# Graph transformer layer: edge softmax attention, gated skip and layer norm

A Trainium2 kernel in raw Bass, and a series of changes to it. Each change is traced through the code, then its result is given.

The kernel first projects the nodes into key, value and query tables in DRAM, then walks 392 groups of 512 edges in 196 pairs. Pool gathers key and value rows, SP loads edge features and query windows, PE forms projections and windowed sums, DVE computes logits and running maxima, and ACT computes exponentials and stores sums. Each store writes 127 rows of `sum_tab`, while a window's first row goes to `first_tab` and is merged afterwards. DVE tests whether the edge order allows this grouped path; a general path, which zeroes all of `sum_tab` itself, stands beside it. Explicit semaphore counts order the reuse of buffers, and a final phase normalises and writes the nodes.

## The inputs

The reference program's inputs, by name, type and shape:

~~~text
x: float32 [12500, 128]
src: int32 [200000]
dst: int32 [200000]
edge_attr_128: float32 [200000, 128]
L0_gnn_Wq: float32 [128, 128]
L0_gnn_bq: float32 [128]
L0_gnn_Wk: float32 [128, 128]
L0_gnn_bk: float32 [128]
L0_gnn_Wv: float32 [128, 128]
L0_gnn_bv: float32 [128]
L0_gnn_We: float32 [128, 128]
L0_gnn_Wskip: float32 [128, 128]
L0_gnn_bskip: float32 [128]
L0_gnn_Wbeta: float32 [384, 1]
L0_gnn_ln_gamma: float32 [128]
L0_gnn_ln_beta: float32 [128]
~~~

## The kernel

This version passes the check below. Parts that the changes do not touch are left out, as marked.

~~~python
from contextlib import ExitStack
import concourse.bass as bass
from concourse import mybir
F32 = mybir.dt.float32
BF16 = mybir.dt.bfloat16
I32 = mybir.dt.int32
ALU = mybir.AluOpType
ACT = mybir.ActivationFunctionType
AX_X = mybir.AxisListType.X
RMAX = bass.bass_isa.ReduceOp.max
P = 128
H = 8
D = 16
C = H * D
N_NODES = 12500
N_EDGES = 200000
TILES_G = 4
EDGES_G = TILES_G * P
TILES_Q = 2 * TILES_G
PAIRS = 2 * -(-N_EDGES // (4 * EDGES_G))
GROUPS = 2 * PAIRS
TILES = GROUPS * TILES_G
EDGES = TILES * P
BLOCKS = 99
ROWS = BLOCKS * P
OUT_BLOCKS = 98
AC = C + H
PAIR = TILES_Q * P
FP = PAIRS // 2
FK = GROUPS // FP
LAG = 4
EPS = 1e-5
RANGE = 60.0
BIG = 1e30
TB = 3
TSLOTS = 3
FB = 7
ROUND = 4
KVQ_DMAS = 6
W_DMAS = 6
ZERO_DMAS = 11
ZERO_W = BLOCKS * AC // ZERO_DMAS
def build(nc, xT, x, eaT, srcT, dstT, dst, edgeT, w, out):
    ctx = ExitStack()
    with ctx:
        def sb(name, shape, dt=F32):
            return ctx.enter_context(nc.sbuf_tensor(name, shape, dt))
        def ps(name, shape):
            return ctx.enter_context(nc.psum_tensor(name, shape, F32))
        def sem(name):
            return ctx.enter_context(nc.semaphore(name))
        kv_tab = nc.dram_tensor("kv_tab", (ROWS, 2 * C), F32).ap()
        q_tab = nc.dram_tensor("q_tab", (ROWS, C), F32).ap()
        sum_tab = nc.dram_tensor("sum_tab", (ROWS, AC), F32).ap()
        first_tab = nc.dram_tensor("first_tab", (GROUPS, AC), F32).ap()
        max_tab = nc.dram_tensor("max_tab", (ROWS, H), F32).ap()
        rel_row = nc.dram_tensor("rel_row", (1, EDGES), BF16).ap()
        e_ps = [ps(f"e_ps{u}", [P, 512]) for u in range(2)]
        q_ps = [ps(f"q_ps{u}", [P, 512]) for u in range(2)]
        sum_ps = [ps(f"sum_ps{u}", [P, 512]) for u in range(2)]
        max_ps = ps("max_ps", [P, 512])
        neg_ps = ps("neg_ps", [P, 512])
        w_kvq = sb("w_kvq", [P, 3 * C])
        b_kvq = sb("b_kvq", [P, 3 * C])
        we = sb("we", [P, C])
        wskip = sb("wskip", [P, C + 1])
        skip_row = sb("skip_row", [1, C + 1])
        skip_junk = sb("skip_junk", [P, C])
        bskip = sb("bskip", [P, C])
        wbeta = sb("wbeta", [P, 3, C])
        w_out = sb("w_out", [P, C])
        w_skip = sb("w_skip", [P, C])
        gamma = sb("gamma", [P, C])
        beta_ln = sb("beta_ln", [P, C])
        ident = sb("ident", [P, P])
        ones_f = sb("ones_f", [1, P])
        iota_n = sb("iota_n", [P, P])
        iota_pn = sb("iota_pn", [P, P])
        part_id = sb("part_id", [P, 1])
        zeros = sb("zeros", [P, ZERO_W])
        xt_buf = sb("xt_buf", [P, TSLOTS, TB * P])
        tab_buf = sb("tab_buf", [P, TSLOTS, TB, 3 * C])
        src_all = sb("src_all", [P, TILES], I32)
        dst_all = sb("dst_all", [P, TILES], I32)
        neg_rel = sb("neg_rel", [P, TILES])
        first = sb("first", [1, GROUPS])
        first_b = sb("first_b", [P, GROUPS])
        rel_rows = sb("rel_rows", [PAIRS // 2, 2 * PAIR], BF16)
        bad = sb("bad", [P, 4])
        bad_all = sb("bad_all", [P, 1])
        flag = sb("flag", [P, 1], I32)
        lows = sb("lows", [P, PAIRS])
        spread = sb("spread", [P, 4])
        wide = sb("wide", [P, 1], I32)
        kv = sb("kv", [P, 4, TILES_G, 2 * C])
        ea = sb("ea", [P, 2, 2 * EDGES_G])
        row_b = sb("row_b", [P, 2, 2 * EDGES_G], BF16)
        q_win = sb("q_win", [P, 4, C])
        hot_ne = sb("hot_ne", [P, 4, EDGES_G])
        dist_en = sb("dist_en", [P, 2, TILES_G, P], BF16)
        hot_en = sb("hot_en", [P, 4, TILES_G, P])
        kve = sb("kve", [P, 4, TILES_G, 2, C])
        prod = sb("prod", [P, 2, EDGES_G])
        logit = sb("logit", [P, TILES * H])
        top = sb("top", [P, 2])
        neg_pair = sb("neg_pair", [1, 1])
        neg_max = sb("neg_max", [1, 2])
        used_b = sb("used_b", [P, PAIRS])
        neg_end = sb("neg_end", [P, 1])
        wv = sb("wv", [P, 4, TILES_G, AC])
        sums = sb("sums", [P, 4, AC])
        ends = sb("ends", [P, 2])
        edge_i = sb("edge_i", [FP, 3, FK], I32)
        edge_f = sb("edge_f", [FP, 3, FK])
        highs = sb("highs", [FP, FK])
        gaps = sb("gaps", [FP, FK])
        again = sb("again", [FP, FK])
        put_i = sb("put_i", [FP, FK], I32)
        pair_id = sb("pair_id", [FP, PAIRS])
        own = sb("own", [FP, 2, PAIRS])
        own_junk = sb("own_junk", [FP, 2, PAIRS])
        alike = sb("alike", [FP, FK, GROUPS])
        lower = sb("lower", [FP, FK, GROUPS])
        negs = sb("negs", [FP, 2 + FK])
        scales = sb("scales", [FP, 2 + FK])
        firsts = prod[0:FP, :, :].rearrange("p s e -> p (s e)")[:, 0:FK * AC].rearrange("p (k c) -> p k c", k=FK)
        base = kv[0:FP, 0, :, :].rearrange("p t c -> p (t c)")[:, 0:FK * AC].rearrange("p (k c) -> p k c", k=FK)
        g_kve = kve[:, 2, 0, :, :]
        g_kv = kv[:, 0, 0, :]
        g_q = kv[:, 0, 1, 0:C]
        g_ea = ea[:, 0, 0:P]
        g_prod = prod[:, 0, 0:C]
        g_dst = prod[:, 1, 0:P].bitcast(I32)
        g_dst_f = prod[:, 1, P:2 * P]
# ... lines 135 to 153 left out
        def part(*shape):
            size = 1
            for n in shape:
                size *= n
            view = logit[:, carve[0]:carve[0] + size]
            carve[0] += size
            if len(shape) == 1:
                return view
            names = ["a", "b", "c"][:len(shape)]
            return view.rearrange(f"p ({' '.join(names)}) -> p {' '.join(names)}", **dict(zip(names, shape)))
        n_sum = [part(FB, AC) for _ in range(2)]
        tab_flat = tab_buf[:, :, :, :].rearrange("p s b c -> p (s b c)")
        n_x = [tab_flat[:, k * FB * C:(k + 1) * FB * C].rearrange("p (b c) -> p b c", c=C) for k in range(2)]
# ... lines 167 to 194 left out
        tab_st = [sem(f"tab_st{s}") for s in range(TSLOTS)]
        zero_st = sem("zero_st")
        setup = sem("setup")
        first_mm = sem("first_mm")
        rel_st = sem("rel_st")
        bad_ok = sem("bad_ok")
        flag_ok = sem("flag_ok")
        low_ok = sem("low_ok")
        lows_ok = sem("lows_ok")
        wide_steps = sem("wide_steps")
        spread_ok = sem("spread_ok")
        wide_ok = sem("wide_ok")
        ea_ld = [sem(f"ea_ld{p}") for p in range(2)]
        row_ld = [sem(f"row_ld{p}") for p in range(2)]
        qw_ld = [sem(f"qw_ld{p}") for p in range(2)]
        kv_ld = [sem(f"kv_ld{s}") for s in range(4)]
        e_ok = sem("e_ok")
        q_ok = sem("q_ok")
        topT_ok = sem("topT_ok")
        maxb_ok = sem("maxb_ok")
        sum_ok = sem("sum_ok")
        hotne_ok = sem("hotne_ok")
        disten_ok = sem("disten_ok")
        negm_ok = sem("negm_ok")
        exp_ok = sem("exp_ok")
        sums_ok = sem("sums_ok")
        kve_ok = sem("kve_ok")
        prod_ok = sem("prod_ok")
        logit_ok = sem("logit_ok")
        top_ok = sem("top_ok")
        negp_ok = sem("negp_ok")
        max_ok = sem("max_ok")
        hoten_ok = sem("hoten_ok")
        wv_ok = sem("wv_ok")
        rows_st = [sem(f"rows_st{p}") for p in range(2)]
        load_free = sem("load_free")
        edge_ld = sem("edge_ld")
        gap_ok = sem("gap_ok")
        again_ok = sem("again_ok")
        put_ok = sem("put_ok")
        mask_ok = sem("mask_ok")
        lower_ok = sem("lower_ok")
        end_ok = sem("end_ok")
        negs_ok = sem("negs_ok")
# ... lines 239 to 299 left out
        G_OWN, G_EXP, G_WV, G_DVE = 4, 18, 20, 23
        batches = OUT_BLOCKS // FB
        @block.sync
        def _(sp):
# ... lines 304 to 307 left out
            def table_load(i, j):
                sp.dma_start(xt_buf[:, j, :], xT[:, bass.ds((i * TSLOTS + j) * (TB * P), TB * P)]
                             ).then_inc(xt_ld[j], 16)
            def table_store(i, j):
                sp.wait_ge(tab_ev, (i * TSLOTS + j + 1) * TB)
                rows = bass.ds((i * TSLOTS + j) * TB, TB)
                sp.dma_start(kv_rows[:, rows, :], tab_buf[:, j, :, 0:2 * C]).then_inc(tab_st[j], 16)
                sp.dma_start(q_rows[:, rows, :], tab_buf[:, j, :, 2 * C:3 * C]).then_inc(tab_st[j], 16)
# ... lines 316 to 341 left out
            def load_x(b, p):
                sp.dma_start(n_x[p], x_rows[:, bass.ds(b * FB, FB), :]).then_inc(x_ld[p], 16)
            def load_xt(b, p):
                sp.dma_start(n_xt[p], xT[:, bass.ds(b * (FB * P), FB * P)]).then_inc(nxt_ld[p], 16)
            def first_x():
                for p in range(2):
                    load_xt(p, p)
                    load_x(p, p)
            def window(g):
                return sp.value_load(dst_all[0:1, g * TILES_G:g * TILES_G + 1], min_val=0, max_val=N_NODES)
            def load_edges(q):
                if q >= 2:
                    sp.wait_ge(e_ok, 2 * q - 2)
                sp.dma_start(ea[:, q % 2, :], eaT[:, q * PAIR:(q + 1) * PAIR]).then_inc(ea_ld[q % 2], 16)
            def load_row(q):
                if q >= 2:
                    sp.wait_ge(hotne_ok, 2 * q - 2)
                sp.dma_start(row_b[:, q % 2, :], rel_row[:, q * PAIR:(q + 1) * PAIR].to_broadcast([P, PAIR])
                             ).then_inc(row_ld[q % 2], 16)
            def load_queries(q):
                nodes = [window(2 * q + u) for u in range(2)]
                if q >= 2:
                    sp.wait_ge(q_ok, 2 * q - 2)
                    sp.sem_inc(load_free, 1)
                for u in range(2):
                    sp.dma_start(q_win[:, 2 * (q % 2) + u, :], q_tab[bass.ds(nodes[u], P), :]
                                 ).then_inc(qw_ld[q % 2], 16)
            with sp.If(grouped):
                def zero_sums(first, end):
                    for k in range(first, end):
                        sp.dma_start(sum_zero[:, k * ZERO_W:(k + 1) * ZERO_W], zeros[:, :]).then_inc(zero_st, 16)
                for q in range(2):
                    load_edges(q)
                    load_row(q)
                    load_queries(q)
                sp.wait_ge(zeros_ok, 1)
                zero_sums(0, ZERO_DMAS // 2)
                load_row(2)
                for q in range(2, PAIRS):
                    load_edges(q)
                    if q == 2:
                        zero_sums(ZERO_DMAS // 2, ZERO_DMAS)
                    load_queries(q)
                    if q + 1 < PAIRS:
                        load_row(q + 1)
                first_x()
                for p in range(2):
                    sp.wait_ge(rows_st[p], 16 * (PAIRS // 2))
                sp.dma_start(firsts[:, :, :], first_tab.rearrange("(p k) c -> p k c", k=FK)).then_inc(firsts_ld, 16)
                sp.wait_ge(sums_st, 16 * GROUPS)
                sp.wait_ge(fix_st, 16 * FK)
            with sp.Else():
                first_x()
            sp.wait_ge(wide_ok, 1)
            general = sp.value_load(wide[0:1, 0:1], min_val=0, max_val=1)
            with sp.If(general):
                for k in range(ZERO_DMAS):
                    sp.dma_start(sum_zero[:, k * ZERO_W:(k + 1) * ZERO_W], zeros[:, :]).then_inc(g_init, 16)
                sp.wait_ge(g_low_ok, 1)
                sp.dma_start(max_tab.rearrange("(p j) h -> p (j h)", p=P), g_low).then_inc(g_init, 16)
                def tile_load(t):
                    sp.dma_start(g_ea, eaT[:, bass.ds(t * P, P)]).then_inc(g_ld, 16)
                    sp.dma_start(g_dst, dst_line[:, bass.ds(t * P, P)].to_broadcast([P, P])).then_inc(g_ld, 16)
                tile_load(0)
                with sp.Fori(1, TILES) as t:
                    for k in range(2):
                        sp.wait_ge(g_io[k], 16 * t)
                    tile_load(t)
                sp.wait_ge(g_init, 16 * (ZERO_DMAS + 1))
                for k in range(2):
                    sp.wait_ge(g_io[k], 16 * TILES)
            def load_sums(b, p):
                sp.dma_start(n_sum[p], sum_rows[:, bass.ds(b * FB, FB), :]).then_inc(n_ld[p], 16)
            def node_store(b, p):
                sp.wait_ge(norm_ok[1], b + 1)
                sp.dma_start(out_rows[:, bass.ds(b * FB, FB), :], n_res[p]).then_inc(n_out[p], 16)
# ... lines 418 to 448 left out
        def _(pool):
            pool.memset(zeros[:, :], 0.0).then_inc(zeros_ok, 1)
            pool.iota(iota_pn[:, :], [[-1, P]], base=0, channel_multiplier=1,
                      allow_small_or_imprecise_dtypes=True).then_inc(iota_ok, 1)
# ... lines 453 to 458 left out
            pool.wait_ge(setup, 9)
            pool.partition_all_reduce(bad_all[:, :], bad[:, 3:4], P, RMAX).then_inc(bad_ok, 1)
            pool.wait_ge(flag_ok, 1)
            grouped = pool.value_load(flag[0:1, 0:1], min_val=0, max_val=1)
            for j in range(TSLOTS):
                pool.wait_ge(tab_st[j], 32 * tab_rounds)
            def gather(q):
                par = q % 2
                for u in range(2):
                    s = 2 * par + u
                    if q >= 2:
                        pool.wait_ge(kve_ok, 2 * q + u - 3)
                    for t in range(TILES_G):
                        tile = (2 * q + u) * TILES_G + t
                        pool.indirect_dma_start(
                            out=kv[:, s, t, :], out_offset=None, in_=kv_tab[:, :],
                            in_offset=bass.IndirectOffsetOnAxis(ap=src_all[:, tile:tile + 1], axis=0),
                        ).then_inc(kv_ld[s], 16)
                for u in range(2):
                    pool.wait_ge(kv_ld[2 * par + u], 16 * TILES_G * (q // 2 + 1))
            with pool.If(grouped):
                pool.wait_ge(ix_ld, 16)
                for q in range(PAIRS):
                    gather(q)
                pool.wait_ge(sums_st, 16 * GROUPS)
                for k in range(FK):
                    pool.indirect_dma_start(
                        out=base[:, k, :], out_offset=None, in_=sum_tab[:, :],
                        in_offset=bass.IndirectOffsetOnAxis(ap=edge_i[:, 0, k:k + 1], axis=0),
                    ).then_inc(base_ld, 16)
                pool.wait_ge(put_ok, 1)
                pool.wait_ge(fix_ok, FK)
                for k in range(FK):
                    pool.indirect_dma_start(
                        out=sum_tab[:, :], out_offset=bass.IndirectOffsetOnAxis(ap=put_i[:, k:k + 1], axis=0),
                        in_=base[:, k, :], in_offset=None, bounds_check=ROWS - 1, oob_is_err=False,
                    ).then_inc(fix_st, 16)
            pool.wait_ge(wide_steps, 2)
# ... lines 497 to 499 left out
            with pool.If(general):
                def tile_rows(t):
# ... lines 502 to 505 left out
                    pool.sem_inc(g_go, 1)
                    for k, (to, table, col) in enumerate(((g_kv, kv_tab, 0), (g_q, q_tab, 1), (g_old, sum_tab, 1),
                                                          (g_old_max[:, :], max_tab, 1))):
                        pool.indirect_dma_start(
# ... lines 510 to 513 left out
                    pool.sem_inc(g_go, 1)
                    for k, (table, of) in enumerate(((sum_tab, g_new), (max_tab, g_max[:, :]))):
                        pool.indirect_dma_start(
                            out=table[:, :], out_offset=bass.IndirectOffsetOnAxis(ap=g_put[:, :], axis=0),
                            in_=of, in_offset=None, bounds_check=ROWS - 1, oob_is_err=False,
                        ).then_inc(g_io[k], 16)
                pool.wait_ge(ix_ld, 16)
                pool.wait_ge(g_init, 16 * (ZERO_DMAS + 1))
                tile_rows(0)
                with pool.Fori(1, TILES) as t:
# ... lines 524 to 529 left out
            def deviation(b, p, k):
                pool.wait_ge(mv_ok[k], b + 1)
                pool.sem_inc(power_ok, 1)
                pool.tensor_scalar(n_var[:, p, k, :], n_mv[:, p, k, :, 1], EPS, None, ALU.add).then_inc(var_ok[k], 1)
                pool.wait_ge(var_ok[k], b + 1)
                pool.tensor_tensor(n_inv[:, p, k, :], n_var[:, p, k, :], power[:, :], ALU.pow).then_inc(inv_ok[k], 1)
            def difference(b, p):
                pool.wait_ge(skip_ok, b + 1)
                pool.wait_ge(att_ok, b + 1)
                pool.tensor_tensor(n_skip[p][:, :, 0:C], n_skip[p][:, :, 0:C], n_att[p], ALU.subtract
                                   ).then_inc(diff_ok, 1)
            def scale(b, p):
                pool.wait_ge(norm_ok[0], b + 1)
                pool.tensor_tensor(n_att[p], n_att[p], gamma[:, :].unsqueeze(1).to_broadcast([P, FB, C]), ALU.mult
                                   ).then_inc(gamma_ok, 1)
            def centre(b, p):
                pool.wait_ge(gamma_ok, b + 1)
                pool.tensor_tensor(n_att[p], n_att[p], beta_ln[:, :].unsqueeze(1).to_broadcast([P, FB, C]), ALU.add
                                   ).then_inc(beta_ok, 1)
            def node_step(b, p, before=2, after=True):
                if before:
                    scale(b - 1, 1 - p)
                if before == 2:
                    deviation(b - 2, p, 1)
                if before:
                    centre(b - 1, 1 - p)
                deviation(b, p, 0)
                if after:
                    difference(b + 1, 1 - p)
# ... lines 559 to 571 left out
        def _(pe):
            pe.wait_ge(w_ok, 1)
            def table_step(i, j, reuse):
                pe.wait_ge(xt_ld[j], 16 * (i + 1))
                for b in range(TB):
                    if reuse:
                        pe.wait_ge(tab_ev, (i * TSLOTS + j - 1) * TB + b + 1)
                    pe.matmul(tab_banks[b][:, 0:3 * C], xt_buf[:, j, b * P:(b + 1) * P], w_kvq[:, :],
                              start=True, stop=True).then_inc(tab_mm, 1)
            for j in range(TSLOTS):
                table_step(0, j, j > 0)
            pe.wait_ge(setup, 2)
            pe.matmul(max_ps[:, 0:GROUPS], ones_f[:, :], first[:, :], start=True, stop=True).then_inc(first_mm, 1)
            with pe.Fori(1, tab_rounds) as i:
                for j in range(TSLOTS):
# ... lines 587 to 613 left out
            def top_row(q, par, first_use=False):
                pe.wait_ge(top_ok, q + 1)
                if not first_use:
                    pe.wait_ge(negp_ok, q)
                pe.transpose(max_ps[0:1, 0:P], top[:, par:par + 1], ident[:, :]).then_inc(topT_ok, 1)
            def max_spread(q, par, copied):
                pe.wait_ge(max_ok, q + 2)
                if copied is not None:
                    pe.wait_ge(negm_ok, copied)
                pe.matmul(neg_ps[:, 0:1], ones_f[:, :], neg_max[:, par:par + 1], start=True, stop=True
                          ).then_inc(maxb_ok, 1)
# ... lines 625 to 649 left out
            with pe.If(grouped):
# ... lines 651 to 671 left out
                max_spread(PAIRS - 1, 1, PAIRS - LAG + 1)
                pe.wait_ge(mask_ok, 2 * FK + 2)
                pe.wait_ge(sums_ok, GROUPS)
                pe.wait_ge(firsts_ok, 2)
# ... lines 676 to 682 left out
            with pe.If(general):
                with pe.Fori(0, TILES) as t:
# ... lines 685 to 691 left out
                    pe.wait_ge(g_dve, G_DVE * t + G_WV)
                    pe.matmul(sum_ps[0][:, 0:AC], g_same, g_wv, start=True, stop=True).then_inc(g_pe, 1)
            pe.wait_ge(wskip_ok, 2)
            def skip_project(b, p, i, reuse):
                pe.wait_ge(nxt_ld[p], 16 * (i + 1))
                if reuse:
                    pe.wait_ge(skip_ok, b)
                for k in range(FB):
                    to = skip_banks[k // 3][:, (k % 3) * (C + 1):(k % 3 + 1) * (C + 1)]
                    pe.matmul(to, n_xt[p][:, k * P:(k + 1) * P], wskip[:, :], start=True, stop=False)
                    mm = pe.matmul(to, ones_f[:, :], skip_row[:, :], start=False, stop=True)
                mm.then_inc(n_mm, 1)
# ... lines 704 to 709 left out
        def _(act):
# ... lines 711 to 714 left out
            def edge_distance(q, u, first_use=False):
                g = 2 * q + u
                if not first_use:
                    act.wait_ge(hoten_ok, g - 1)
                for t in range(TILES_G):
                    last = act.activation(dist_en[:, u, t, :], iota_n[:, :], ACT.Abs,
                                          bias=neg_rel[:, bass.ds(g * TILES_G + t, 1)])
                last.then_inc(disten_ok, 1)
            def edge_one_hot(q, par, u, reuse):
                g = 2 * q + u
                act.wait_ge(disten_ok, g + 1)
                if reuse:
                    act.wait_ge(sum_ok, g - 3)
                act.activation(hot_en[:, 2 * par + u, :, :], dist_en[:, u, :, :], ACT.Relu, bias=1.0, scale=-1.0
                               ).then_inc(hoten_ok, 1)
            def maximum_out(m, cols):
                act.wait_ge(maxb_ok, m + 1)
                act.copy(used_b[:, cols], neg_ps[:, 0:1]).then_inc(negm_ok, 1)
            def weights(q, par, copies, reuse=True):
                act.wait_ge(negm_ok, copies)
                act.wait_ge(logit_ok, 2 * q + 2)
                if reuse:
                    act.wait_ge(sum_ok, 2 * q - 2)
                act.activation(wv[:, 2 * par:2 * par + 2, :, C:AC].rearrange("p a t h -> p (a t) h"),
                               logit[:, bass.ds(q * (TILES_Q * H), TILES_Q * H)].rearrange("p (t h) -> p t h", h=H),
                               ACT.Exp, bias=used_b[:, bass.ds(q, 1)]).then_inc(exp_ok, 1)
            def sums_out(q, par, u, i=None):
                g = 2 * q + u
                act.wait_ge(sum_ok, g + 1)
                if i is not None:
                    act.wait_ge(sums_st, 16 * (g - 3))
                    act.wait_ge(rows_st[par], 16 * i)
                act.copy(sums[:, 2 * par + u, :], sum_ps[u][:, 0:AC]).then_inc(sums_ok, 1)
            def store(q, par, u, first_use=False):
                g = 2 * q + u
                w0 = act.value_load(dst_all[0:1, bass.ds(g * TILES_G, 1)], min_val=0, max_val=N_NODES)
                act.wait_ge(sums_ok, g + 1)
                if first_use and u == 0:
                    act.wait_ge(zero_st, 16 * ZERO_DMAS)
                else:
                    act.wait_ge(sums_st, 16 * g)
                act.dma_start(later_rows[bass.ds(w0, P - 1), :], sums[1:P, 2 * par + u, :]).then_inc(sums_st, 16)
                if u == 1:
                    act.dma_start(first_tab[bass.ds(2 * q, 2), :].rearrange("(one u) c -> one u c", one=1),
                                  sums[0:1, 2 * par:2 * par + 2, :]).then_inc(rows_st[par], 16)
            def step(q, par, i, first=None):
                stores = first is None or first >= 2
                if stores:
                    for u in range(2):
                        sums_out(q - 2, par, u, i - 1 if first is None else None)
                if first is None:
                    maximum_out(q - LAG, bass.ds(q, 1))
                edge_distance(q, 0, first == 0)
                edge_one_hot(q, par, 0, first is None or first >= 2)
                edge_distance(q, 1, first == 0)
                if stores:
                    store(q - 2, par, 0, first == 2)
                if first == 0:
                    act.wait_ge(maxb_ok, 1)
                    act.copy(used_b[:, 0:LAG], neg_ps[:, 0:1].to_broadcast([P, LAG])).then_inc(negm_ok, 1)
                weights(q, par, q - LAG + 2 if first is None else 1, first is None or first >= 2)
                edge_one_hot(q, par, 1, first is None or first >= 2)
                if stores:
                    store(q - 2, par, 1)
            with act.If(grouped):
# ... lines 780 to 790 left out
                act.wait_ge(maxb_ok, PAIRS - LAG + 1)
                act.copy(neg_end[:, :], neg_ps[:, 0:1]).then_inc(end_ok, 1)
                act.wait_ge(end_ok, 1)
                act.wait_ge(negs_ok, 3)
                act.activation(scales[:, :], negs[:, :], ACT.Exp, scale=-1.0, bias=neg_end[0:FP, :]).then_inc(scales_ok, 1)
            act.wait_ge(wide_ok, 1)
            general = act.value_load(wide[0:1, 0:1], min_val=0, max_val=1)
# ... lines 798 to 801 left out
            def skip_out(b, p, reuse=True):
                act.wait_ge(n_mm, b + 1)
                if reuse:
                    act.wait_ge(mix_ok, b - 1)
                for k in range(0, FB, 3):
                    n = min(3, FB - k)
                    last = act.copy(n_skip[p][:, k:k + n, :],
                                    skip_banks[k // 3][:, 0:n * (C + 1)].rearrange("p (k c) -> p k c", c=C + 1))
                last.then_inc(skip_ok, 1)
            def gate_exp(b, p):
                act.wait_ge(total_ok, b + 1)
                act.activation(n_gate[:, p, 2, :], n_gate[:, p, 1, :], ACT.Exp, scale=-1.0).then_inc(gexp_ok, 1)
            def twice_x(p, i):
                act.wait_ge(x_ld[p], 16 * (i + 1))
                act.mul(n_x[p], n_x[p], 2.0).then_inc(twice_ok, 1)
            def norm(b, p, k, rows):
                act.wait_ge(off_ok[k], b + 1)
                for j in range(FB):
                    last = act.activation(rows[p][:, j, :], rows[p][:, j, :], ACT.Identity,
                                          bias=n_off[:, p, k, j:j + 1], scale=n_inv[:, p, k, j:j + 1])
                last.then_inc(norm_ok[k], 1)
            def node_step(b, p, i, before=True, reuse=True, after=True):
                if before:
                    norm(b - 2, p, 1, n_res)
                if after:
                    skip_out(b + 1, 1 - p, reuse)
                norm(b, p, 0, n_att)
                if after:
                    gate_exp(b + 1, 1 - p)
                twice_x(p, i)
# ... lines 832 to 843 left out
        def _(dve):
# ... lines 845 to 852 left out
            def table_round(i, reuse=True):
                for j in range(TSLOTS):
                    if reuse:
                        dve.wait_ge(tab_st[j], 32 * i)
                    for b in range(TB):
                        dve.wait_ge(tab_mm, (i * TSLOTS + j) * TB + b + 1)
                        dve.tensor_tensor(tab_buf[:, j, b, :], tab_banks[b][:, 0:3 * C], b_kvq[:, :],
                                          ALU.add).then_inc(tab_ev, 1)
            table_round(0, False)
            dve.wait_ge(dst_ld, 32)
            dve.tensor_copy(first[:, :], dst_all[0:1, 0:TILES:TILES_G]).then_inc(setup, 1)
            dve.tensor_copy(dst_rows_f, dst_rows).then_inc(setup, 1)
            dve.tensor_copy(neg_rel[:, :], dst_all[:, :]).then_inc(setup, 1)
            table_round(1)
            dve.wait_ge(first_mm, 1)
            dve.tensor_copy(first_b[:, :], max_ps[:, 0:GROUPS]).then_inc(setup, 1)
            dve.wait_ge(setup, 4)
            rows4 = dst_rows_f.rearrange("p (g e) -> p g e", e=EDGES_G)
            dve.tensor_tensor(rel_rows[:, :].rearrange("p (g e) -> p g e", e=EDGES_G), rows4,
                              rows4[:, :, 0:1].to_broadcast([PAIRS // 2, 4, EDGES_G]),
                              ALU.subtract).then_inc(row_cast, 1)
            table_round(2)
            rel3 = neg_rel[:, :].rearrange("p (g t) -> p g t", t=TILES_G)
            dve.tensor_tensor(rel3, first_b[:, :].unsqueeze(2).to_broadcast([P, GROUPS, TILES_G]), rel3,
                              ALU.subtract).then_inc(setup, 1)
            dve.memset(bad[:, 2:3], -1.0).then_inc(setup, 1)
            dve.tensor_reduce(highs[:, :], dst_rows_f.rearrange("p (g e) -> p g e", e=EDGES_G), AX_X, ALU.max
                              ).then_inc(setup, 1)
            dve.wait_ge(edge_ld, 16)
            dve.tensor_copy(edge_f[:, :, :], edge_i[:, :, :]).then_inc(gap_ok, 1)
            table_round(3)
            dve.wait_ge(setup, 7)
            dve.tensor_reduce(bad[:, 0:1], neg_rel[:, :], AX_X, ALU.max).then_inc(low_ok, 1)
            dve.wait_ge(gap_ok, 1)
            dve.tensor_tensor(gaps[:, :], highs[:, :], edge_f[:, 1, :], ALU.subtract).then_inc(gap_ok, 1)
            dve.tensor_tensor(again[:, :], edge_f[:, 2, :], edge_f[:, 0, :], ALU.is_equal).then_inc(again_ok, 1)
            table_round(4)
            dve.wait_ge(gap_ok, 2)
            dve.tensor_reduce(bad[0:FP, 2:3], gaps[:, :], AX_X, ALU.max).then_inc(low_ok, 1)
            dve.wait_ge(again_ok, 1)
            dve.scalar_tensor_tensor(put_i[:, :], again[:, :], float(ROWS), edge_f[:, 0, :], ALU.mult, ALU.add
                                     ).then_inc(put_ok, 1)
            dve.tensor_reduce(bad[:, 1:2], neg_rel[:, :], AX_X, ALU.min, negate=True).then_inc(low_ok, 1)
            dve.wait_ge(low_ok, 3)
            dve.tensor_scalar(bad[:, 1:2], bad[:, 1:2], float(1 - P), None, ALU.add).then_inc(setup, 1)
            dve.wait_ge(setup, 8)
            dve.tensor_reduce(bad[:, 3:4], bad[:, 0:3], AX_X, ALU.max).then_inc(setup, 1)
            with dve.Fori(5, tab_rounds) as i:
                table_round(i)
            dve.wait_ge(bad_ok, 1)
            dve.tensor_scalar(flag[:, :], bad_all[:, :], 0.0, None, ALU.is_le).then_inc(flag_ok, 1)
            dve.wait_ge(flag_ok, 1)
            grouped = dve.value_load(flag[0:1, 0:1], min_val=0, max_val=1)
            def keys_values(q, par, u, i, reuse):
                g = 2 * q + u
                s = 2 * par + u
                dve.wait_ge(kv_ld[s], 16 * TILES_G * (i + 1))
                dve.wait_ge(e_ok, g + 1)
                if reuse:
                    dve.wait_ge(wv_ok, g - 3)
                e4 = e_ps[u][:, :].rearrange("p (t c) -> p t c", c=C).unsqueeze(2)
                dve.tensor_tensor(kve[:, s, :, :, :], kv[:, s, :, :].rearrange("p t (a c) -> p t a c", a=2),
                                  e4.to_broadcast([P, TILES_G, 2, C]), ALU.add).then_inc(kve_ok, 1)
            def products(q, par, u, first_use):
                g = 2 * q + u
                s = 2 * par + u
                dve.wait_ge(q_ok, g + 1)
                dve.wait_ge(kve_ok, g + 1)
                if not (first_use and par == 0):
                    dve.wait_ge(logit_ok, g - 1)
                dve.tensor_tensor(prod[:, u, :].rearrange("p (t c) -> p t c", c=C),
                                  q_ps[u][:, :].rearrange("p (t c) -> p t c", c=C),
                                  kve[:, s, :, 0, :], ALU.mult).then_inc(prod_ok, 1)
            def logits(q, par, u):
                g = 2 * q + u
                dve.wait_ge(prod_ok, g + 1)
                dve.tensor_reduce(logit[:, bass.ds(g * (TILES_G * H), TILES_G * H)],
                                  prod[:, u, :].rearrange("p (h d) -> p h d", d=D), AX_X, ALU.add).then_inc(logit_ok, 1)
            def pair_top(q, par, reuse=True):
                dve.wait_ge(logit_ok, 2 * q + 2)
                if reuse:
                    dve.wait_ge(topT_ok, q - 1)
                dve.tensor_reduce(top[:, par:par + 1], logit[:, bass.ds(q * (TILES_Q * H), TILES_Q * H)], AX_X,
                                  ALU.max).then_inc(top_ok, 1)
                dve.tensor_reduce(lows[:, bass.ds(q, 1)], logit[:, bass.ds(q * (TILES_Q * H), TILES_Q * H)], AX_X,
                                  ALU.min, negate=True).then_inc(lows_ok, 1)
            def pair_max(q, par, spread):
                dve.wait_ge(topT_ok, q + 1)
                dve.wait_ge(max_ok, q + 1)
                dve.tensor_reduce(neg_pair[:, :], max_ps[0:1, 0:P], AX_X, ALU.max, negate=True).then_inc(negp_ok, 1)
                dve.wait_ge(negp_ok, q + 1)
                if spread is not None:
                    dve.wait_ge(maxb_ok, spread)
                dve.tensor_tensor(neg_max[:, par:par + 1], neg_max[:, 1 - par:2 - par], neg_pair[:, :],
                                  ALU.min).then_inc(max_ok, 1)
# ... lines 948 to 957 left out
            def node_one_hot(q, par, u, i, reuse=True):
                g = 2 * q + u
                if u == 0:
                    dve.wait_ge(row_ld[par], 16 * (i + 1))
                if reuse:
                    dve.wait_ge(q_ok, g - 3)
                dve.tensor_scalar(hot_ne[:, 2 * par + u, :], row_b[:, par, u * EDGES_G:(u + 1) * EDGES_G],
                                  part_id[:, :], None, ALU.is_equal).then_inc(hotne_ok, 1)
            def step(q, par, i, first=None, ahead=True):
                reuse = first is None or first >= 2
                for u in range(2):
# ... lines 969 to 983 left out
            with dve.If(grouped):
# ... lines 985 to 992 left out
                for c in range(2):
                    dve.tensor_scalar(own[:, c, :], pair_id[:, :], float(c), None, ALU.is_equal).then_inc(mask_ok, 1)
                for q in range(ROUND):
                    step(q, q % 2, q // 2, q)
# ... lines 997 to 1002 left out
                pair_max(PAIRS - 1, 1, PAIRS - LAG)
                dve.wait_ge(mask_ok, 2 * FK + 2)
                dve.wait_ge(negm_ok, PAIRS - LAG + 1)
                by_pair = lower[:, :, :].rearrange("p k (j u) -> p k j u", u=2)
                dve.tensor_tensor(by_pair, by_pair, used_b[0:FP, :].unsqueeze(1).unsqueeze(3).to_broadcast(
                    [FP, FK, PAIRS, 2]), ALU.add).then_inc(lower_ok, 1)
                for c in range(2):
                    dve.tensor_tensor_reduce(own_junk[:, c, :], own[:, c, :], used_b[0:FP, :], 1.0, 0.0, ALU.mult, ALU.add,
                                             negs[:, c:c + 1]).then_inc(negs_ok, 1)
                dve.wait_ge(lower_ok, 1)
                dve.tensor_reduce(negs[:, 2:2 + FK], lower[:, :, :], AX_X, ALU.min).then_inc(negs_ok, 1)
                dve.wait_ge(scales_ok, 1)
                dve.wait_ge(firsts_ld, 16)
# ... lines 1016 to 1018 left out
                dve.wait_ge(lows_ok, PAIRS)
                dve.tensor_reduce(spread[:, 1:2], lows[:, :], AX_X, ALU.max).then_inc(wide_steps, 1)
                dve.wait_ge(end_ok, 1)
                dve.tensor_scalar(spread[:, 0:1], neg_end[:, :], -1.0, None, ALU.mult).then_inc(wide_steps, 1)
                dve.wait_ge(base_ld, 16 * FK)
                for k in range(FK):
                    dve.wait_ge(fix_mm, k + 1 if k % 2 else k + 2)
# ... lines 1026 to 1030 left out
            dve.wait_ge(w_ld, 16 * W_DMAS)
            dve.tensor_tensor(w_out[:, :], wbeta[:, 0, :], wbeta[:, 2, :], ALU.add).then_inc(gate_ok, 1)
            dve.tensor_tensor(w_skip[:, :], wbeta[:, 1, :], wbeta[:, 2, :], ALU.subtract).then_inc(gate_ok, 1)
            dve.wait_ge(gate_ok, 2)
            dve.tensor_tensor_reduce(skip_junk[:, :], wskip[:, 0:C], w_skip[:, :], 1.0, 0.0, ALU.mult, ALU.add,
# ... lines 1036 to 1040 left out
            dve.wait_ge(spread_ok, 1)
            dve.tensor_tensor(spread[:, 0:1], spread[:, 2:3], spread[:, 3:4], ALU.add).then_inc(wide_steps, 1)
            dve.wait_ge(wide_steps, 3)
            dve.tensor_scalar(wide[:, :], spread[:, 0:1], RANGE, 0.0, ALU.is_le, ALU.is_equal).then_inc(wide_ok, 1)
# ... lines 1045 to 1048 left out
                def link(ins):
                    done[0] += 1
                    ins.then_inc(g_dve, 1)
                    dve.wait_ge(g_dve, G_DVE * t + done[0])
# ... lines 1053 to 1097 left out
            def heads(ap):
                return ap.rearrange("p b (h d) -> p b h d", d=D)
            def attention(b, p, i):
                dve.wait_ge(n_ld[p], 16 * (i + 1))
                dve.tensor_scalar(n_rz[:, p, :, :], n_sum[p][:, :, C:AC], 1e-30, None, ALU.max).then_inc(z_ok, 1)
                dve.wait_ge(z_ok, b + 1)
                dve.reciprocal(n_rz[:, p, :, :], n_rz[:, p, :, :]).then_inc(rz_ok, 1)
                dve.wait_ge(rz_ok, b + 1)
                dve.tensor_tensor(heads(n_att[p]), heads(n_sum[p][:, :, 0:C]),
                                  n_rz[:, p, :, :].unsqueeze(3).to_broadcast([P, FB, H, D]), ALU.mult
                                  ).then_inc(att_ok, 1)
# ... lines 1109 to 1118 left out
            def mix(b, p):
                dve.wait_ge(gexp_ok, b + 1)
                dve.tensor_scalar(n_gate[:, p, 2, :], n_gate[:, p, 2, :], 1.0, None, ALU.add).then_inc(gden_ok, 1)
                dve.wait_ge(gden_ok, b + 1)
                dve.reciprocal(n_gate[:, p, 2, :], n_gate[:, p, 2, :]).then_inc(gate_done, 1)
# ... lines 1124 to 1131 left out
            def statistics(b, p, k, rows):
                for j in range(FB):
                    last = dve.bn_stats(n_bn[:, k, j, :], rows[p][:, j, :])
                last.then_inc(bn_ok[k], 1)
                dve.wait_ge(bn_ok[k], b + 1)
                dve.sem_inc(stats_in, 1)
                for j in range(FB):
                    last = dve.bn_aggr(n_mv[:, p, k, j, :], n_bn[:, k, j, :])
                last.then_inc(mv_ok[k], 1)
            def offsets(b, p, k):
                dve.wait_ge(mv_ok[k], b + 1)
                dve.wait_ge(inv_ok[k], b + 1)
                dve.scalar_tensor_tensor(n_off[:, p, k, :], n_mv[:, p, k, :, 0], -1.0, n_inv[:, p, k, :],
                                         ALU.mult, ALU.mult).then_inc(off_ok[k], 1)
            def residual(b, p, reuse, i):
                dve.wait_ge(twice_ok, b + 1)
                dve.wait_ge(beta_ok, b + 1)
                if reuse:
                    dve.wait_ge(n_out[p], 16 * i)
                dve.scalar_tensor_tensor(n_res[p], n_att[p], 0.0, n_x[p], ALU.max, ALU.add).then_inc(res_ok, 1)
            def second_statistics(b, p):
                dve.wait_ge(res_ok, b + 1)
                statistics(b, p, 1, n_res)
# ... lines 1155 to 1182 left out
_WEIGHTS = ("Wq", "bq", "Wk", "bk", "Wv", "bv", "We", "Wskip", "bskip", "Wbeta", "ln_gamma", "ln_beta")
def kernel(**inputs):
# ... lines 1185 to 1207 left out
    aps = {n: nc.dram_tensor(n, a.shape, mybir.dt.from_np(a.dtype), kind="ExternalInput").ap()
           for n, a in arrays.items()}
    out = nc.dram_tensor("out", (OUT_BLOCKS * P, C), F32, kind="ExternalOutput").ap()
# ... lines 1211 to 1215 left out
~~~

## The check

Each version is built for the chip and then run in the instruction-level simulator with its race detector on. The run must end, and the outputs must be finite and agree with the reference within bounds. A version can fail by a data race (a PSUM bank conflict among them), a semaphore race, a deadlock, NaN or inf, wrong values, a read of memory that it has not written, or a refusal by the build. The simulator fills memory that was never written with NaN and refuses most reads of bytes that still belong to an earlier tile.

## Change 1, to the kernel above

~~~diff
--- before.py
+++ after.py
@@ -379,8 +379,6 @@
                 load_row(2)
                 for q in range(2, PAIRS):
                     load_edges(q)
-                    if q == 2:
-                        zero_sums(ZERO_DMAS // 2, ZERO_DMAS)
                     load_queries(q)
                     if q + 1 < PAIRS:
                         load_row(q + 1)
~~~

The change removes the second call of `zero_sums` from the sync engine's pair loop and leaves its definition and first call in place. Two things are to be checked: whether every part of `sum_tab` that is read later is zeroed or stored first, and whether `zero_st` reaches the `16 * ZERO_DMAS` for which `store` waits.

`sum_zero` is cut into `ZERO_DMAS` = 11 slices of `ZERO_W` = 1224 columns, 13464 per partition. The call left, `zero_sums(0, ZERO_DMAS // 2)`, issues slices 0 to 4. Slices 5 to 10, 7344 columns per partition, now depend on the stores alone, so the first place rests on ACT reaching them.

Each zeroing DMA adds 16 to `zero_st`, so five give 80. In `step`, ACT's `store(q - 2, par, 0, first == 2)` is the first store, for group 0 at pair 2. It passes `sums_ok` 1 and then meets `act.wait_ge(zero_st, 16 * ZERO_DMAS)`, which is 176. In the rest of its grouped branch SP loads edges, rows, queries, nodes and `firsts`, none of which increments `zero_st`; it stays 96 short.

ACT is parked ahead of `weights` for pair 2, so `exp_ok` stays at 2 and pair 2 gets no weights. To leave its branch SP must pass `sp.wait_ge(rows_st[p], 16 * (PAIRS // 2))`, 1568, which only ACT's stores raise. SP has no increment left for ACT, and ACT cannot give SP its own: a deadlock.

Verdict: it deadlocks.

Result: the version deadlocked.

~~~text
DeadlockException: Deadlock detected!
simulate(): machine quiescent with 5 timeline(s) still parked — deadlock:
  The program has branches, so an instruction said to be still to come may never run.
  Core 0: ACT is stuck at I-17575 (FusedRegOps, just before kernel.py:754): zero_st (Sem119) is 80 and must be >= 176. Everything found on this core that adds to it has run; SP I-242 (DMACopy, kernel.py:372) is the last in program order.
  Core 0: PE is stuck at I-13003 (EventSemaphore, just before kernel.py:631): wv_ok (Sem157) is 4 and must be >= 5. DVE I-15353 (TensorTensor, kernel.py:952) would add 1, but comes 1 instruction after I-15352, where DVE is stuck; 19 more instructions would add to it.
[cut]
~~~

## Change 2, to the kernel above

~~~diff
--- before.py
+++ after.py
@@ -375,7 +375,8 @@
                     load_row(q)
                     load_queries(q)
                 sp.wait_ge(zeros_ok, 1)
-                zero_sums(0, ZERO_DMAS // 2)
+                for row in (0, ROWS - P):
+                    sp.dma_start(sum_tab[row:row + P, :], zeros[:, 0:AC]).then_inc(zero_st, 16)
                 load_row(2)
                 for q in range(2, PAIRS):
                     load_edges(q)
~~~

The change replaces the first `zero_sums` call by two DMAs that zero the first and last `P` rows of `sum_tab`, keeping the later call. Two things are to be checked: whether the increments of `zero_st` add up to the count awaited in `store`, and whether the row DMAs and the remaining `zero_sums` DMAs write disjoint bytes or are ordered.

The two row DMAs add 32 to `zero_st`. The later `zero_sums(ZERO_DMAS // 2, ZERO_DMAS)` issues slices 5 to 10, six DMAs, adding 96. The sum is 128, while `store` awaits `16 * ZERO_DMAS` = 176, so ACT's first store could never pass. That is one fault, but a hang shows only once every engine has stopped.

Earlier, SP issues its writes. The first row DMA covers rows 0 to 127. A partition of `sum_zero` holds 13464 elements, 99 rows of 136; slice 5 starts at column 6120, so in partition 0 it covers rows 45 to 53. Those rows are written twice. Between the two DMAs SP waits in `load_row(2)` for `hotne_ok` 2 and in `load_edges(2)` for `e_ok` 2, neither of which reports a zeroing DMA's completion.

Both DMAs use SP's queue, yet the Trainium skill's page "DMA: Bandwidth & Descriptors" says a shared queue does not order writes; only an awaited completion does. Both write 0.0, so the bytes end the same in either order, but it is an unordered double write: a data race, met before the hang.

Verdict: it fails with a data race.

Result: the version failed with a data race.

~~~text
RaceCondition: Single-core race (core 0)
WRITE(sum_tab) without proper synchronization with prior op WRITE(sum_tab) that updates zero_st to 16, but this WRITE only waited on zero_st >= 0. Both are SDMA packets (numbered per (queue, engine) ring, over the whole run, in the order their producers registered them): prior is packets on HWDGE queue of SP (qSPDynamicHW) engines 0,1,2,3,4,5,6,7,8,9,10,11,12,13,14,15 (#124 on engine 0); current is packets on HWDGE queue of SP (qSPDynamicHW) engines 0,1,2,3,4,5,6,7,8,9,10,11,12,13,14,15 (#128 on engine 0): the two DMAs spray these bytes over their engines differently (or the simulator does not [cut]
[cut]
~~~

## Change 3, to the kernel above

~~~diff
--- before.py
+++ after.py
@@ -113,7 +113,7 @@
         edge_i = sb("edge_i", [FP, 3, FK], I32)
         edge_f = sb("edge_f", [FP, 3, FK])
         highs = sb("highs", [FP, FK])
-        gaps = sb("gaps", [FP, FK])
+        gaps = sb("gaps", [FP, 2, FK])
         again = sb("again", [FP, FK])
         put_i = sb("put_i", [FP, FK], I32)
         pair_id = sb("pair_id", [FP, PAIRS])
@@ -367,20 +367,16 @@
                     sp.dma_start(q_win[:, 2 * (q % 2) + u, :], q_tab[bass.ds(nodes[u], P), :]
                                  ).then_inc(qw_ld[q % 2], 16)
             with sp.If(grouped):
-                def zero_sums(first, end):
-                    for k in range(first, end):
-                        sp.dma_start(sum_zero[:, k * ZERO_W:(k + 1) * ZERO_W], zeros[:, :]).then_inc(zero_st, 16)
                 for q in range(2):
                     load_edges(q)
                     load_row(q)
                     load_queries(q)
                 sp.wait_ge(zeros_ok, 1)
-                zero_sums(0, ZERO_DMAS // 2)
+                for row in (0, ROWS - P):
+                    sp.dma_start(sum_tab[row:row + P, :], zeros[:, 0:AC]).then_inc(zero_st, 16)
                 load_row(2)
                 for q in range(2, PAIRS):
                     load_edges(q)
-                    if q == 2:
-                        zero_sums(ZERO_DMAS // 2, ZERO_DMAS)
                     load_queries(q)
                     if q + 1 < PAIRS:
                         load_row(q + 1)
@@ -474,8 +470,6 @@
                             out=kv[:, s, t, :], out_offset=None, in_=kv_tab[:, :],
                             in_offset=bass.IndirectOffsetOnAxis(ap=src_all[:, tile:tile + 1], axis=0),
                         ).then_inc(kv_ld[s], 16)
-                for u in range(2):
-                    pool.wait_ge(kv_ld[2 * par + u], 16 * TILES_G * (q // 2 + 1))
             with pool.If(grouped):
                 pool.wait_ge(ix_ld, 16)
                 for q in range(PAIRS):
@@ -750,7 +744,7 @@
                 w0 = act.value_load(dst_all[0:1, bass.ds(g * TILES_G, 1)], min_val=0, max_val=N_NODES)
                 act.wait_ge(sums_ok, g + 1)
                 if first_use and u == 0:
-                    act.wait_ge(zero_st, 16 * ZERO_DMAS)
+                    act.wait_ge(zero_st, 32)
                 else:
                     act.wait_ge(sums_st, 16 * g)
                 act.dma_start(later_rows[bass.ds(w0, P - 1), :], sums[1:P, 2 * par + u, :]).then_inc(sums_st, 16)
@@ -884,11 +878,13 @@
             dve.wait_ge(setup, 7)
             dve.tensor_reduce(bad[:, 0:1], neg_rel[:, :], AX_X, ALU.max).then_inc(low_ok, 1)
             dve.wait_ge(gap_ok, 1)
-            dve.tensor_tensor(gaps[:, :], highs[:, :], edge_f[:, 1, :], ALU.subtract).then_inc(gap_ok, 1)
+            dve.tensor_tensor(gaps[:, 0, :], highs[:, :], edge_f[:, 1, :], ALU.subtract).then_inc(gap_ok, 1)
+            dve.scalar_tensor_tensor(gaps[:, 1, :], edge_f[:, 0, :], float(1 - P), edge_f[:, 2, :], ALU.add, ALU.subtract
+                                     ).then_inc(gap_ok, 1)
             dve.tensor_tensor(again[:, :], edge_f[:, 2, :], edge_f[:, 0, :], ALU.is_equal).then_inc(again_ok, 1)
             table_round(4)
-            dve.wait_ge(gap_ok, 2)
-            dve.tensor_reduce(bad[0:FP, 2:3], gaps[:, :], AX_X, ALU.max).then_inc(low_ok, 1)
+            dve.wait_ge(gap_ok, 3)
+            dve.tensor_reduce(bad[0:FP, 2:3], gaps[:, :, :].rearrange("p a k -> p (a k)"), AX_X, ALU.max).then_inc(low_ok, 1)
             dve.wait_ge(again_ok, 1)
             dve.scalar_tensor_tensor(put_i[:, :], again[:, :], float(ROWS), edge_f[:, 0, :], ALU.mult, ALU.add
                                      ).then_inc(put_ok, 1)
~~~

The change zeroes only the first and last `P` rows of `sum_tab`, lowers the `zero_st` wait to match, adds a second row to `gaps`, and drops `gather`'s closing `kv_ld` waits. Two things are to be checked: whether `kve_ok` alone orders each reuse of a `kv` slot and its `kv_ld`, and whether the `gaps` test guarantees that every `sum_tab` row read was written.

`gather(q)` fills slot `2 * par + u`, last used by group 2q+u-4. `pool.wait_ge(kve_ok, 2 * q + u - 3)` is that group's own increment, raised by `keys_values`, which first waited for `kv_ld[s]` at `16 * TILES_G * (i + 1)`. All four gathers of the previous round have therefore landed and been read before the next four are issued, so `kv_ld[s]` never counts two rounds at once. Pairs 0 and 1 take four fresh slots, and `base` reuses slot 0 only after `sums_st` reaches 16 * 392.

The copy into `edge_f` and the two `gaps` rows make `gap_ok` 3, the count awaited. Row 0 holds each group's highest destination at or below plane 1, the next first node. Row 1 requires plane 0 to be at most 127 above plane 2, the preceding first node. A positive value clears `flag`, which closes the grouped branch.

Each store writes the 127 rows after its first node, so it reaches the next one, and `sums_st` keeps stores in sequence. Up to the first window's first node the first strip serves, if plane 2 of group 0, filled in lines left out, is at most 0. Group 391 starts at edge 200192, past the 200000 real ones, so with the padding at `N_NODES`, the bound in `window`, its store covers rows 12501 to 12627 and runs into the second strip. The zeroed strips, rows 0 to 127 and 12544 to 12671, are disjoint and give exactly the awaited 32.

Verdict: it passes the check.

Result: the version passed the check.

## Change 4, to the kernel above

~~~diff
--- before.py
+++ after.py
@@ -750,7 +750,7 @@
                 w0 = act.value_load(dst_all[0:1, bass.ds(g * TILES_G, 1)], min_val=0, max_val=N_NODES)
                 act.wait_ge(sums_ok, g + 1)
                 if first_use and u == 0:
-                    act.wait_ge(zero_st, 16 * ZERO_DMAS)
+                    act.wait_ge(zero_st, 32)
                 else:
                     act.wait_ge(sums_st, 16 * g)
                 act.dma_start(later_rows[bass.ds(w0, P - 1), :], sums[1:P, 2 * par + u, :]).then_inc(sums_st, 16)
~~~

The change lowers the count of `zero_st` for which the first `store` waits from `16 * ZERO_DMAS` to 32, leaving the `zero_sums` calls as they are. Two things are to be checked: whether a `zero_st` value of 32 identifies which zeroing DMAs have landed, and whether every `zero_sums` write is ordered before the `later_rows` stores to the same bytes.

SP issues slices 0 to 4 through `zero_sums(0, ZERO_DMAS // 2)`, worth 80 on `zero_st`, and slices 5 to 10 at `if q == 2:`, worth 96 more. All eleven DMAs share the semaphore. The first five alone can carry it past 32, before slice 5 has even been issued, so a passed wait for 32 says nothing about slices 5 to 10.

A partition of `sum_zero` is 13464 elements, 99 rows of 136, and a slice is 9 rows, so slices 5 to 10 are rows 45 to 98 of every 99. ACT's first store writes 127 consecutive rows of `sum_tab`, which always include some of these; with w0 at 0 they include rows 45 to 53, slice 5 of partition 0. Its waits are `sums_ok` 1 and `zero_st` 32, while slice 5, the sixth DMA, brings the count to 96.

The zeros travel on SP's queue and the sums on ACT's. The Trainium skill's page "DMA: Bandwidth & Descriptors" leaves the completion semaphore as the only order between them. A late zero overwrites stored sums: two unordered writes to `sum_tab`.

Verdict: it fails with a data race.

Result: the version failed with a data race.

~~~text
RaceCondition: Single-core race (core 0)
WRITE(sum_tab) without proper synchronization with prior op WRITE(sum_tab) that updates zero_st to 96, but this WRITE only waited on zero_st >= 80. Both are SDMA packets (numbered per (queue, engine) ring, over the whole run, in the order their producers registered them): prior is packets on HWDGE queue of SP (qSPDynamicHW) engines 0,1,2,3,4,5,6,7,8,9,10,11,12,13,14,15 (#131 on engine 0); current is packets on HWDGE queue of Activation (qActDynamicHW) engines 0 (#0 on engine 0): different DMA queues, and nothing but a waited semaphore orders packets across queues. Remedy: wait the earlier DMA' [cut]
[cut]
~~~
